# A change to a kernel

A Trainium2 kernel in raw Bass. Each change is traced through the code before it is run; then its result is given, and at the end why.

## The inputs

From the reference program:

~~~python
kernel_name = 'mk_conv_preact_d1_conv_nchw768_a461b6'
_drawn_inputs = setup_inputs
def setup_inputs(seed: int = 0):
    np.random.seed(seed)
    _w = jnp.asarray
    def _rec_inputs():
        import jax
        import jax.numpy as jnp
        _gk = jax.random.key(seed)
        x = -0.0001538 + 1 * jax.random.normal(jax.random.fold_in(_gk, 1), (8, 768, 32, 32), jnp.float32)
        return x
    x = _rec_inputs()
    def _L0_conv_setup():
        import jax, jax.numpy as jnp
        import numpy as np
        HEADS = 12
        key = jax.random.key(seed)
        ks = jax.random.split(key, 5)
        B, C, H, W = (8, 768, 32, 32)
        s = 1.0 / np.sqrt(C)
        x = jax.random.normal(ks[0], (B, C, H, W), dtype=jnp.float32)
        Wq = jax.random.normal(ks[1], (C, C), dtype=jnp.float32) * s
        Wk = jax.random.normal(ks[2], (C, C), dtype=jnp.float32) * s
        Wv = jax.random.normal(ks[3], (C, C), dtype=jnp.float32) * s
        Wp = jax.random.normal(ks[4], (C, C), dtype=jnp.float32) * s
        return {'x': x, 'Wq': Wq, 'Wk': Wk, 'Wv': Wv, 'Wp': Wp}
    _L0_conv_all = _L0_conv_setup()
    _L0_conv_in = {k: v for k, v in _L0_conv_all.items() if k in ('Wq', 'Wk', 'Wv', 'Wp', )}
    del _L0_conv_all
    return {
        "x": x,
        "L0_conv_Wq": _L0_conv_in["Wq"],
        "L0_conv_Wk": _L0_conv_in["Wk"],
        "L0_conv_Wv": _L0_conv_in["Wv"],
        "L0_conv_Wp": _L0_conv_in["Wp"],
    }
def setup_inputs(seed=0):
    import zlib
    import numpy as np
    out = dict(_drawn_inputs(seed))
    spreads = {}
    factors = {}
    for name, (base, spread) in spreads.items():
        noise = np.random.default_rng([zlib.crc32(name.encode()), seed]).standard_normal(out[name].shape)
        drawn = base * np.exp(spread * noise) if base else spread * noise
        out[name] = jnp.asarray(drawn.astype(out[name].dtype))
    for name, factor in factors.items():
        out[name] = (out[name] * factor).astype(out[name].dtype)
    return out
~~~

## The kernel

This version passes the check below. Parts that the changes do not touch are left out, as marked.

~~~python
from contextlib import ExitStack
import concourse.bass as bass
from concourse import mybir
F32 = mybir.dt.float32
F32R = mybir.dt.float32r
I32 = mybir.dt.int32
ALU = mybir.AluOpType
ACT = mybir.ActivationFunctionType
AX = mybir.AxisListType
P = 128
BANK = 512
HEADS = 12
GROUPS = 32
EPS = 1e-5
def f32(ap):
    return ap.bitcast(F32)
class Shapes:
    def __init__(self, x):
        self.B, self.C, self.N = x.shape
        self.KT = self.C // P
        self.DH = self.C // HEADS
        self.HALVES = self.N // BANK
        self.MT = self.N // P
        self.NH = self.B * HEADS
def project_phase(nc, S, x, weights, ident_in, avg_in, wp_dram, q_dram, k_dram, v_dram, psum):
    B, C, N, KT, DH = S.B, S.C, S.N, S.KT, S.DH
    TP = 3
    WG = KT * KT // TP
    VC = C // 2
    VH = VC // DH
    NT = BANK // P
    RING = 4
    PER_HALF = 2 * KT + 2 * NT
    NCH = C * N // P // BANK
    assert PER_HALF % RING == 0
    with ExitStack() as ctx:
        def sb(name, shape, dt=F32):
            return ctx.enter_context(nc.sbuf_tensor(name, shape, dt))
        def sem(name):
            return ctx.enter_context(nc.semaphore(name))
# ... lines 41 to 56 left out
        spread = sb("spread", [P, 1])
# ... lines 58 to 80 left out
        group_done = sem("group_done")
        hi_done = sem("hi_done")
        lo_done = sem("lo_done")
        stored = [sem(f"stored{r}") for r in range(RING)]
        x_v = x.rearrange("b (p k) n -> b p k n", k=KT)
        CHAIN = 5 + 3 * 4 + 1
        NEXT_AT = (0, 2)
        STATS_AT, AGGREGATE_AT = 11, 17
        def known(n):
            return isinstance(n, int)
        def wait(eng, s, n):
            if not (known(n) and n <= 0):
                eng.wait_ge(s, n)
        STORES = [sum(2 if g < 2 * KT else 1 for g in range(r, PER_HALF, RING)) for r in range(RING)]
        def stored_before(unit, g):
            r = g % RING
            return 16 * (unit * STORES[r] + sum(2 if h < 2 * KT else 1 for h in range(r, g, RING)))
# ... lines 98 to 102 left out
        def prepared(half, g):
            kt = g - NEXT_AT[half]
            return kt if 0 <= kt < KT else None
# ... lines 106 to 317 left out
def attend_phase(nc, S, x, wp_dram, q_dram, k_dram, v_dram, o_dram, recip_dram, out, psum):
    B, C, N, KT, DH, MT, NH = S.B, S.C, S.N, S.KT, S.DH, S.MT, S.NH
    SLOTS = 3
    PARTS = 4
    RING = 3
    BODY = KT
    LAG = HEADS + 1
    SCALE = float(DH) ** -0.5
    SUMS_AT, OUT_AT = 2, 4
    OUT_STEPS = MT - OUT_AT
    assert BODY % SLOTS == 0 and (SLOTS * MT * 2) % RING == 0 and MT == 8 and HEADS == 2 * KT
    scores = psum[:, 0:RING, :]
    rows = psum[:, 3:5, :].rearrange("p a n -> p (a n)")
    heads = psum[:, 5:7, :].rearrange("p a n -> p (a n)")
    small = psum[:, 7, :]
    with ExitStack() as ctx:
        def sb(name, shape, dt=F32):
            return ctx.enter_context(nc.sbuf_tensor(name, shape, dt))
        def sem(name):
            return ctx.enter_context(nc.semaphore(name))
        q = sb("q", [P, SLOTS, N], F32R)
        k = sb("k", [P, SLOTS, N], F32R)
        q_m = sb("q_m", [P, SLOTS, N], F32R)
        k_m = sb("k_m", [P, SLOTS, N], F32R)
        v = sb("v", [P, SLOTS, MT, P], F32R)
        p_all = sb("p_all", [P, 2, N])
        p_hi = sb("p_hi", [P, PARTS, N], F32R)
        p_lo = sb("p_lo", [P, PARTS, N], F32R)
        sums = sb("sums", [P, SLOTS, N])
        neg_max = sb("neg_max", [P, SLOTS, MT], F32R)
        recip = sb("recip", [P, MT])
        recip_all = sb("recip_all", [DH, N])
        low_half = sb("low_half", [DH, N])
        o = sb("o", [DH, N])
        o_hi = sb("o_hi", [DH, N], F32R)
        o_lo = sb("o_lo", [DH, N], F32R)
        one = sb("one", [P, 1])
        wp = sb("wp", [P, 2, KT, C], F32R)
        a = sb("a", [P, KT, 2, BANK], F32R)
        y = sb("y", [P, 2, BANK])
        wp_in = sem("wp_in")
        qk_in = [sem(f"qk_in{s}") for s in range(SLOTS)]
# ... lines 360 to 363 left out
        max_done = sem("max_done")
        s_ready = sem("s_ready")
        exp_done = sem("exp_done")
        hi_done = sem("p_hi_done")
        lo_done = sem("p_lo_done")
        added = sem("added")
        pv_done = sem("pv_done")
        sums_ready = sem("sums_ready")
        recip_done = sem("recip_done")
        recip_out = sem("recip_out")
        recip_in = sem("recip_in")
        low_done = sem("low_done")
        un_done = sem("un_done")
        o_done = sem("o_done")
        o_hi_done = sem("o_hi_done")
        o_lo_done = sem("o_lo_done")
        o_hi_out = sem("o_hi_out")
        o_lo_out = sem("o_lo_out")
        a_in = [sem(f"a_in{t}") for t in range(KT)]
        x_in = [sem(f"res_in{r}") for r in range(2)]
        group_done = sem("out_group_done")
        y_done = sem("y_done")
        y_out = [sem(f"y_out{r}") for r in range(2)]
        def known(n):
            return isinstance(n, int)
        def wait(eng, s, n):
            if not (known(n) and n <= 0):
                eng.wait_ge(s, n)
        def all_heads(eng, head):
            for g in range(LAG + BODY):
                head(g, g % BODY, g >= LAG)
            with eng.Fori(LAG // BODY + 1, (NH - 1) // BODY) as u:
                for j in range(BODY):
                    head(u * BODY + (j + 1), (j + 1) % BODY, True, u=u, j=j)
            for g in range((NH - 1) // BODY * BODY + 1, NH):
                head(g, g % BODY, True)
        assert LAG % BODY == 1 and LAG // BODY == 2
        def turn(g, ring, u, j):
            return g // ring if u is None else u * (BODY // ring) + (j + 1) // ring
        SETS = 1 + 3 * SLOTS
        block = ctx.enter_context(nc.Block())
        @block.sync
        def _(sp):
            def load(g, e, before):
                wait(sp, s_ready, before * MT * 2)
                ch = bass.ds(g * DH, DH)
                for dst, src in ((q[0:DH], q_dram[0]), (k[0:DH], k_dram[0]), (q[DH:P], q_dram[1]), (k[DH:P], k_dram[0]),
                                 (q_m[0:DH], q_dram[0]), (k_m[0:DH], k_dram[1])):
                    sp.dma_start(f32(dst[:, e, :]), src[ch, :]).then_inc(qk_in[e], 16)
                wait(sp, pv_done, before * MT)
                sp.dma_start(f32(v[:, e, :, :]), v_dram[bass.ds(g, 1)].rearrange("a p m d -> (a p) m d")).then_inc(v_in[e], 16)
            def maxima(g, e):
                sp.wait_ge(max_done, (g + 1) * MT)
                sp.dma_start(f32(q_m[DH:DH + 1, e, :]).rearrange("a (p t) -> a p t", t=MT),
                             f32(neg_max[:, e, :])).then_inc(max_in, 16)
            def head(g, m, b, hb, last=False):
                group = not (known(b) and b * HEADS + hb < LAG)
                if not (known(b) and b * HEADS + hb + 2 >= NH):
                    load(g + 2, (m + 2) % SLOTS, g)
                if not (known(g) and g < 2):
                    store_head(g - 2)
                if group and not (known(g) and g == LAG):
                    store_group(g - LAG - 1, *where(b, hb - 1))
                if group:
                    load_group(g - LAG, *where(b, hb))
                if not (known(g) and g == 0):
                    spread(g - 1)
                if not (known(g) and g == NH - 1):
                    maxima(g + 1, (m + 1) % SLOTS)
            def where(b, hb):
                n = hb - 1
                return (b - 1, n // KT, n % KT) if n >= 0 else (b - 2, 1, n + KT)
            def place(t, b, half, ot):
                return t[bass.ds(b, 1), ot * P:(ot + 1) * P, half * BANK:(half + 1) * BANK].rearrange("a p n -> (a p) n")
            def store_group(n, b, half, ot):
                sp.wait_ge(y_done, n + 1)
                sp.dma_start(place(out, b, half, ot), y[:, ot % 2, :]).then_inc(y_out[ot % 2], 16)
            def load_group(n, b, half, ot):
                if ot == 0:
                    sp.wait_ge(o_hi_out, (b + 1) * (HEADS * 16))
                    sp.wait_ge(o_lo_out, (b + 1) * (HEADS * 16))
                    for kt in range(KT):
                        sp.dma_start(f32(a[:, kt, :, :]), o_dram[:, bass.ds(b * C + kt * P, P), half * BANK:(half + 1) * BANK]
                                     .rearrange("s p n -> p s n")).then_inc(a_in[kt], 16)
                r = ot % 2
                before = b * HEADS // 2 + half * (KT // 2) + ot // 2 if known(b) else b * (HEADS // 2) + (half * (KT // 2) + ot // 2)
                wait(sp, y_out[r], 16 * before)
                sp.dma_start(y[:, r, :], place(x, b, half, ot)).then_inc(x_in[r], 16)
            def spread(g):
                sp.wait_ge(recip_done, g + 1)
                sp.dma_start(recip_dram[0], recip[:]).then_inc(recip_out, 16)
                sp.wait_ge(recip_out, 16 * (g + 1))
                sp.dma_start(recip_all[:], recip_dram[0:1].rearrange("a p t -> a (p t)").broadcast_to([DH, N])).then_inc(recip_in, 16)
            def store_head(g):
                ch = bass.ds(g * DH, DH)
                sp.wait_ge(o_hi_done, g + 1)
                sp.dma_start(o_dram[0, ch, :], f32(o_hi[:])).then_inc(o_hi_out, 16)
                sp.wait_ge(o_lo_done, g + 1)
                sp.dma_start(o_dram[1, ch, :], f32(o_lo[:])).then_inc(o_lo_out, 16)
            load(0, 0, 0)
# ... lines 464 to 478 left out
            store_head(NH - 2)
            store_group(NH - LAG - 1, *where(B - 1, HEADS - 1))
            load_group(NH - LAG, *where(B, 0))
            spread(NH - 1)
            store_head(NH - 1)
            for hb in range(1, HEADS + 1):
                store_group((B - 1) * HEADS + hb - 2, *where(B, hb - 1))
                load_group((B - 1) * HEADS + hb - 1, *where(B, hb))
            store_group(NH - 1, *where(B, HEADS))
            for r in range(2):
                sp.wait_ge(y_out[r], 16 * NH // 2)
        @block.gpsimd
        def _(pool):
            def add(g, e, t):
                if t == 1:
                    wait(pool, sums_ready, g - SLOTS + 1)
                pool.wait_ge(exp_done, (g * MT + t + 1) * 2)
                if t > 1:
                    pool.wait_ge(added, g * (MT - 1) + t - 1)
                if t == 6:
                    wait(pool, o_done, g)
                first = p_all[:, 0, :] if t == 1 else sums[:, e, :]
                pool.tensor_tensor(sums[:, e, :], first, p_all[:, t % 2, :], ALU.add).then_inc(added, 1)
            def divide(g, adds):
                pool.wait_ge(added, adds)
                pool.wait_ge(recip_in, 16 * (g + 1))
                pool.wait_ge(un_done, g + 1)
                pool.tensor_tensor(o[:], o[:], recip_all[:], ALU.mult).then_inc(o_done, 1)
            def head(g, m, groups, u=None, j=None):
                for t in range(MT):
                    if t:
                        add(g, m % SLOTS, t)
                    if not (known(g) and g == 0):
                        if t == 5:
                            divide(g - 1, g * (MT - 1) + 5)
            all_heads(pool, head)
            divide(NH - 1, NH * (MT - 1))
        @block.tensor
        def _(pe):
            PRODUCTS = [(kt, wpart, apart) for kt in range(KT) for wpart, apart in ((0, 0), (0, 1), (1, 0))]
            PER_STEP = -(-len(PRODUCTS) // OUT_STEPS)
            def scores_by_query(g, e, t, count):
                if count is not None:
                    pe.wait_ge(qk_in[e], 96 * count)
                wait(pe, max_done, g * MT + t)
                queries = q[:, e, :].rearrange("p (n t) -> p t n", t=MT)[:, t, :]
                for h in range(2):
                    mm = pe.matmul(rows[:, h * BANK:(h + 1) * BANK], queries, k[:, e, h * BANK:(h + 1) * BANK],
                                   start=True, stop=True)
                mm.then_inc(rows_ready, 1)
            def scores_by_key(g, e, t):
                if t == 0:
                    pe.wait_ge(max_in, 16 * (g + 1))
                for h in range(2):
                    n = (g * MT + t) * 2 + h
                    r = ((e * MT + t) * 2 + h) % RING
                    cols, keys = slice(h * BANK, (h + 1) * BANK), slice(t * P, (t + 1) * P)
                    wait(pe, exp_done, n - RING + 1)
                    pe.matmul(scores[:, r, :], k[:, e, keys], q[:, e, cols], start=True, stop=False)
                    pe.matmul(scores[:, r, :], k_m[:, e, keys], q_m[:, e, cols], start=False,
                              stop=True).then_inc(s_ready, 1)
            def values(g, e, t, count=None):
                pe.wait_ge(lo_done, g * MT + t + 1)
                if t == 0:
                    wait(pe, un_done, g)
                    pe.wait_ge(v_in[e], 16 * count)
                r = t % PARTS
                for h in range(2):
                    cols = slice(h * BANK, (h + 1) * BANK)
                    pe.matmul(heads[:, cols], v[:, e, t, :], p_hi[:, r, cols], start=(t == 0), stop=False)
                    mm = pe.matmul(heads[:, cols], v[:, e, t, :], p_lo[:, r, cols], start=False, stop=(t == MT - 1))
                mm.then_inc(pv_done, 1)
            def add_up(g, e):
                pe.wait_ge(added, (g + 1) * (MT - 1))
                wait(pe, y_done, g - LAG + 1)
                for t in range(MT):
                    queries = sums[:, e, :].rearrange("p (n t) -> p t n", t=MT)[:, t, :]
                    mm = pe.matmul(small[:, t:t + 1], queries, one[:, 0:1], start=True, stop=True)
                mm.then_inc(sums_ready, 1)
            def output(bank, ot, products, count):
                for kt, wpart, apart in products:
                    first = (kt, wpart, apart) == PRODUCTS[0]
                    final = (kt, wpart, apart) == PRODUCTS[-1]
                    if ot == 0 and (wpart, apart) == (0, 0):
                        pe.wait_ge(a_in[kt], 16 * count)
                    mm = pe.matmul(bank, wp[:, wpart, kt, ot * P:(ot + 1) * P], a[:, kt, apart, :], start=first, stop=final)
                    if final:
                        mm.then_inc(group_done, 1)
# ... lines 567 to 569 left out
            def head(g, m, groups, u=None, j=None):
                e, nxt, prev = m % SLOTS, (m + 1) % SLOTS, (m - 1) % SLOTS
                first, last = known(g) and g == 0, known(g) and g == NH - 1
                for t in range(MT):
                    scores_by_key(g, e, t)
                    if not last and t < MT - 1:
                        count = None
                        if t == 0:
                            count = (g + 1) // SLOTS + 1 if u is None else u * (BODY // SLOTS) + ((j + 2) // SLOTS + 1)
                        scores_by_query(g + 1, nxt, t if t <= 3 else t + 1, count)
                    if t < 2 and not first:
                        values(g - 1, prev, MT - 2 + t)
                    if t == SUMS_AT and not first:
                        add_up(g - 1, prev)
                    if t == 3:
                        values(g, e, 0, turn(g, SLOTS, u, j) + 1)
                    if t > 2:
                        values(g, e, t - 2)
                    if t == 3 and not last:
                        scores_by_query(g + 1, nxt, 4, None)
                    if groups and t >= OUT_AT:
                        if t == OUT_AT:
                            pe.wait_ge(recip_done, g)
                            if known(g) and g == LAG or u is not None and j == 0:
                                pe.wait_ge(wp_in, 32)
                        ot = (m - 1) % BODY
                        i = (t - OUT_AT) * PER_STEP
                        count = None if ot else (g - LAG) // KT + 1 if u is None else u - 1
                        output(small, ot, PRODUCTS[i:i + PER_STEP], count)
# ... lines 599 to 601 left out
            add_up(NH - 1, (NH - 1) % SLOTS)
            pe.wait_ge(recip_done, NH)
            for n in range(NH - LAG, NH):
                wait(pe, y_done, n - 1 if n > NH - LAG else n)
                output(psum[:, 7 if n % 2 else 0, :], n % KT, PRODUCTS, n // KT + 1)
        @block.scalar
        def _(act):
            def take_low(g):
                act.wait_ge(pv_done, (g + 1) * MT)
                wait(act, un_done, g)
                act.copy(low_half[:], heads[DH:P, :]).then_inc(low_done, 1)
            def high_out(g):
                act.wait_ge(o_done, g + 1)
                wait(act, o_hi_out, 16 * g)
                act.copy(o_hi[:], o[:]).then_inc(o_hi_done, 1)
            def head(g, m, groups, u=None, j=None):
                begins = known(g) and g == 0
                for t in range(MT):
                    n = g * MT + t
                    if t == 2 and not begins:
                        take_low(g - 1)
                    wait(act, added, g * (MT - 1) + (t - 2 if t > 2 else t - 1))
                    wait(act, lo_done, n - 1)
                    for h in range(2):
                        r = ((m % SLOTS * MT + t) * 2 + h) % RING
                        act.wait_ge(s_ready, 2 * n + h + 1)
                        act.activation(p_all[:, t % 2, h * BANK:(h + 1) * BANK], scores[:, r, :], ACT.Exp,
                                       scale=SCALE).then_inc(exp_done, 1)
                    act.wait_ge(exp_done, 2 * n + 2)
                    wait(act, pv_done, n - PARTS + 1)
                    act.copy(p_hi[:, t % PARTS, :], p_all[:, t % 2, :]).then_inc(hi_done, 1)
                    if not begins:
                        if t == 7:
                            high_out(g - 1)
            all_heads(act, head)
            take_low(NH - 1)
            high_out(NH - 1)
        @block.vector
        def _(dve):
            def row_max(g, e, t):
                dve.wait_ge(rows_ready, g * MT + t + 1)
                if t == 0:
                    wait(dve, max_in, 16 * (g - SLOTS + 1))
                dve.tensor_reduce(neg_max[:, e, t:t + 1], rows, AX.X, ALU.max, negate=True).then_inc(max_done, 1)
            def low_part(g, t):
                n = g * MT + t
                dve.wait_ge(hi_done, n + 1)
                dve.tensor_tensor(p_lo[:, t % PARTS, :], p_all[:, t % 2, :], f32(p_hi[:, t % PARTS, :]),
                                  ALU.subtract).then_inc(lo_done, 1)
            def take_head(g):
                dve.wait_ge(low_done, g + 1)
                wait(dve, o_hi_done, g)
                wait(dve, o_lo_done, g)
                dve.tensor_tensor(o[:], heads[0:DH, :], low_half[:], ALU.add).then_inc(un_done, 1)
            def low_out(g):
                dve.wait_ge(o_hi_done, g + 1)
                wait(dve, o_lo_out, 16 * g)
                dve.tensor_tensor(o_lo[:], o[:], f32(o_hi[:]), ALU.subtract).then_inc(o_lo_done, 1)
            def reciprocals(g):
                dve.wait_ge(sums_ready, g + 1)
                wait(dve, recip_out, 16 * g)
                dve.reciprocal(recip[:], small[:, 0:MT]).then_inc(recip_done, 1)
            def add_x(n, r, count, bank=small):
                dve.wait_ge(group_done, n + 1)
                dve.wait_ge(x_in[r], 16 * count)
                dve.tensor_tensor(y[:, r, :], bank, y[:, r, :], ALU.add).then_inc(y_done, 1)
            dve.memset(one[:], 1.0).then_inc(set_done, 1)
            for e in range(SLOTS):
                dve.memset(f32(q_m[DH:P, e, :]), 0.0).then_inc(set_done, 1)
                dve.memset(f32(k_m[DH:P, e, :]), 0.0).then_inc(set_done, 1)
            dve.wait_ge(set_done, 1 + 2 * SLOTS)
            for e in range(SLOTS):
                dve.memset(f32(k_m[DH:DH + 1, e, :]), 1.0).then_inc(set_done, 1)
            for t in range(MT):
                row_max(0, 0, t)
            def head(g, m, groups, u=None, j=None):
                begins, last = known(g) and g == 0, known(g) and g == NH - 1
                nxt = (m + 1) % SLOTS
                for t in range(MT):
                    if t == SUMS_AT + 1 and not begins:
                        reciprocals(g - 1)
                    if not last and t < MT - 1:
                        row_max(g + 1, nxt, t if t <= 3 else t + 1)
                    if t == 2 and not begins:
                        take_head(g - 1)
                    low_part(g, t)
                    if t == 3 and not last:
                        row_max(g + 1, nxt, 4)
                    if t == 0 and not (known(g) and g < 2):
                        low_out(g - 2)
                    if t == 0 and not (known(g) and g <= LAG):
                        n, r = g - LAG - 1, m % 2
                        add_x_when(n, r, g, u, j)
            def add_x_when(n, r, g, u, j):
                if u is not None:
                    add_x(n, r, u * (BODY // 2) + ((j - LAG) // 2 + 1))
                else:
                    add_x(n, r, n // 2 + 1)
            all_heads(dve, head)
            low_out(NH - 2)
            take_head(NH - 1)
            add_x(NH - LAG - 1, (NH - LAG - 1) % 2, (NH - LAG - 1) // 2 + 1)
            reciprocals(NH - 1)
            low_out(NH - 1)
            for n in range(NH - LAG, NH):
                add_x(n, n % 2, n // 2 + 1, psum[:, 7 if n % 2 else 0, :])
def build(nc, x, wq, wk, wv, wp, ident_in, avg_in, scratch, out):
    S = Shapes(x)
    assert S.C % P == 0 and S.N == 2 * BANK and 2 * S.DH == P and (S.C // GROUPS) % S.KT == 0
    q_dram, k_dram, v_dram, o_dram, wp_dram, recip_dram = scratch
    with nc.psum_tensor("psum", [P, 8, BANK], F32) as psum:
        project_phase(nc, S, x, (wp, wq, wk, wv), ident_in, avg_in, wp_dram, q_dram, k_dram, v_dram, psum)
        attend_phase(nc, S, x, wp_dram, q_dram, k_dram, v_dram, o_dram, recip_dram, out, psum)
def kernel(x, L0_conv_Wq, L0_conv_Wk, L0_conv_Wv, L0_conv_Wp):
# ... lines 716 to 729 left out
    args = [nc.dram_tensor("in_" + n, a.shape, F32, kind="ExternalInput").ap() for n, a in arrays.items()]
# ... lines 731 to 734 left out
    scratch = [nc.dram_tensor(n, s, F32, kind="Internal").ap() for n, s in shapes.items()]
    out = nc.dram_tensor("out", (Bn, Cn, Nn), F32, kind="ExternalOutput").ap()
# ... lines 737 to 740 left out
~~~

## The check

Each version is built for the chip and then run in the instruction-level simulator with its race detector on. The run must end, and the outputs must be finite and agree with the reference within bounds. A version can fail by a data race, a semaphore race, a deadlock, NaN or inf, wrong values, a read of memory that it has not written, or a refusal by the build. The simulator fills memory that was never written with NaN and refuses most reads of bytes that still belong to an earlier tile.

## Change 1, to the kernel above

~~~diff
--- before.py
+++ after.py
@@ -321,10 +321,12 @@
     PARTS = 4
     RING = 3
     BODY = KT
-    LAG = HEADS + 1
+    EXPS = 3
+    LAG = HEADS + 3
     SCALE = float(DH) ** -0.5
-    SUMS_AT, OUT_AT = 2, 4
-    OUT_STEPS = MT - OUT_AT
+    OUT_BY_STEP = (2, 2, 5, 0, 2, 2, 2, 3)
+    EARLY = 4
+    assert sum(OUT_BY_STEP) == 3 * KT and (SLOTS * MT) % EXPS == 0
     assert BODY % SLOTS == 0 and (SLOTS * MT * 2) % RING == 0 and MT == 8 and HEADS == 2 * KT
     scores = psum[:, 0:RING, :]
     rows = psum[:, 3:5, :].rearrange("p a n -> p (a n)")
@@ -340,21 +342,21 @@
         q_m = sb("q_m", [P, SLOTS, N], F32R)
         k_m = sb("k_m", [P, SLOTS, N], F32R)
         v = sb("v", [P, SLOTS, MT, P], F32R)
-        p_all = sb("p_all", [P, 2, N])
+        p_all = sb("p_all", [P, EXPS, N])
         p_hi = sb("p_hi", [P, PARTS, N], F32R)
         p_lo = sb("p_lo", [P, PARTS, N], F32R)
         sums = sb("sums", [P, SLOTS, N])
         neg_max = sb("neg_max", [P, SLOTS, MT], F32R)
         recip = sb("recip", [P, MT])
         recip_all = sb("recip_all", [DH, N])
-        low_half = sb("low_half", [DH, N])
-        o = sb("o", [DH, N])
+        o = sb("o", [DH, 2, N])
         o_hi = sb("o_hi", [DH, N], F32R)
         o_lo = sb("o_lo", [DH, N], F32R)
         one = sb("one", [P, 1])
         wp = sb("wp", [P, 2, KT, C], F32R)
         a = sb("a", [P, KT, 2, BANK], F32R)
         y = sb("y", [P, 2, BANK])
+        a_last = [(q, k)[kt // SLOTS][:, kt % SLOTS, :].rearrange("p (s n) -> p s n", s=2) for kt in range(KT)]
         wp_in = sem("wp_in")
         qk_in = [sem(f"qk_in{s}") for s in range(SLOTS)]
         v_in = [sem(f"v_in{s}") for s in range(SLOTS)]
@@ -377,11 +379,10 @@
         o_done = sem("o_done")
         o_hi_done = sem("o_hi_done")
         o_lo_done = sem("o_lo_done")
-        o_hi_out = sem("o_hi_out")
-        o_lo_out = sem("o_lo_out")
+        o_out = sem("o_out")
         a_in = [sem(f"a_in{t}") for t in range(KT)]
         x_in = [sem(f"res_in{r}") for r in range(2)]
-        group_done = sem("out_group_done")
+        kt_done = sem("out_kt_done")
         y_done = sem("y_done")
         y_out = [sem(f"y_out{r}") for r in range(2)]
         def known(n):
@@ -390,63 +391,76 @@
             if not (known(n) and n <= 0):
                 eng.wait_ge(s, n)
         def all_heads(eng, head):
-            for g in range(LAG + BODY):
+            for g in range(PEELED):
                 head(g, g % BODY, g >= LAG)
-            with eng.Fori(LAG // BODY + 1, (NH - 1) // BODY) as u:
+            with eng.Fori(PEELED // BODY, NH // BODY - 1) as u:
                 for j in range(BODY):
-                    head(u * BODY + (j + 1), (j + 1) % BODY, True, u=u, j=j)
-            for g in range((NH - 1) // BODY * BODY + 1, NH):
+                    head(u * BODY + j, j, True, u=u)
+            for g in range(NH - BODY, NH):
                 head(g, g % BODY, True)
-        assert LAG % BODY == 1 and LAG // BODY == 2
-        def turn(g, ring, u, j):
-            return g // ring if u is None else u * (BODY // ring) + (j + 1) // ring
+        PEELED = (LAG // BODY + 1) * BODY
+        assert NH % BODY == 0 and PEELED >= LAG + 3
+        def turn(g, ring, u, m):
+            return g // ring if u is None else u * (BODY // ring) + m // ring
+        def exps(e, t):
+            return (e * MT + t) % EXPS
+        DIVIDE_AT, HIGH_AT = 3, 5
         SETS = 1 + 3 * SLOTS
         block = ctx.enter_context(nc.Block())
         @block.sync
         def _(sp):
-            def load(g, e, before):
+            def load(g, e, before, stored=None):
                 wait(sp, s_ready, before * MT * 2)
                 ch = bass.ds(g * DH, DH)
                 for dst, src in ((q[0:DH], q_dram[0]), (k[0:DH], k_dram[0]), (q[DH:P], q_dram[1]), (k[DH:P], k_dram[0]),
-                                 (q_m[0:DH], q_dram[0]), (k_m[0:DH], k_dram[1])):
+                                 (q_m[0:DH], q_dram[0])):
                     sp.dma_start(f32(dst[:, e, :]), src[ch, :]).then_inc(qk_in[e], 16)
+                if stored is not None:
+                    sp.wait_ge(o_out, stored)
+                sp.dma_start(f32(k_m[0:DH, e, :]), k_dram[1, ch, :]).then_inc(qk_in[e], 16)
                 wait(sp, pv_done, before * MT)
                 sp.dma_start(f32(v[:, e, :, :]), v_dram[bass.ds(g, 1)].rearrange("a p m d -> (a p) m d")).then_inc(v_in[e], 16)
             def maxima(g, e):
                 sp.wait_ge(max_done, (g + 1) * MT)
                 sp.dma_start(f32(q_m[DH:DH + 1, e, :]).rearrange("a (p t) -> a p t", t=MT),
                              f32(neg_max[:, e, :])).then_inc(max_in, 16)
-            def head(g, m, b, hb, last=False):
-                group = not (known(b) and b * HEADS + hb < LAG)
-                if not (known(b) and b * HEADS + hb + 2 >= NH):
-                    load(g + 2, (m + 2) % SLOTS, g)
-                if not (known(g) and g < 2):
-                    store_head(g - 2)
-                if group and not (known(g) and g == LAG):
+            def head(g, m, b, hb):
+                number = b * HEADS + hb if known(b) else None
+                if number is None or number >= 2:
+                    spread(g - 2)
+                if number is None or number > LAG:
                     store_group(g - LAG - 1, *where(b, hb - 1))
-                if group:
-                    load_group(g - LAG, *where(b, hb))
-                if not (known(g) and g == 0):
-                    spread(g - 1)
-                if not (known(g) and g == NH - 1):
+                if number is None or number >= LAG:
+                    load_x(*where(b, hb))
+                if number is None or number >= 3:
+                    store_head(g - 3)
+                begins = (hb + 1 - LAG) % KT == 0 and (number is None or number + 1 >= LAG)
+                if number is None or number + 2 < NH:
+                    load(g + 2, (m + 2) % SLOTS, g, (where(b, hb + 1)[0] + 1) * (HEADS * 32) if begins else None)
+                if begins:
+                    for kt in range(EARLY):
+                        load_a(a, g - LAG, *where(b, hb + 1)[:2], kt)
+                if number is None or number < NH - 1:
                     maxima(g + 1, (m + 1) % SLOTS)
+                if begins:
+                    for kt in range(EARLY, KT):
+                        load_a(a, g - LAG, *where(b, hb + 1)[:2], kt)
             def where(b, hb):
-                n = hb - 1
+                n = hb - (LAG - HEADS)
                 return (b - 1, n // KT, n % KT) if n >= 0 else (b - 2, 1, n + KT)
             def place(t, b, half, ot):
                 return t[bass.ds(b, 1), ot * P:(ot + 1) * P, half * BANK:(half + 1) * BANK].rearrange("a p n -> (a p) n")
             def store_group(n, b, half, ot):
                 sp.wait_ge(y_done, n + 1)
                 sp.dma_start(place(out, b, half, ot), y[:, ot % 2, :]).then_inc(y_out[ot % 2], 16)
-            def load_group(n, b, half, ot):
-                if ot == 0:
-                    sp.wait_ge(o_hi_out, (b + 1) * (HEADS * 16))
-                    sp.wait_ge(o_lo_out, (b + 1) * (HEADS * 16))
-                    for kt in range(KT):
-                        sp.dma_start(f32(a[:, kt, :, :]), o_dram[:, bass.ds(b * C + kt * P, P), half * BANK:(half + 1) * BANK]
-                                     .rearrange("s p n -> p s n")).then_inc(a_in[kt], 16)
+            def load_a(to, n, b, half, kt):
+                wait(sp, kt_done, n * KT + kt + 1)
+                sp.dma_start(f32(to[kt] if isinstance(to, list) else to[:, kt, :, :]),
+                             o_dram[:, bass.ds(b * C + kt * P, P), half * BANK:(half + 1) * BANK]
+                             .rearrange("s p n -> p s n")).then_inc(a_in[kt], 16)
+            def load_x(b, half, ot):
                 r = ot % 2
-                before = b * HEADS // 2 + half * (KT // 2) + ot // 2 if known(b) else b * (HEADS // 2) + (half * (KT // 2) + ot // 2)
+                before = b * (HEADS // 2) + (half * (KT // 2) + ot // 2)
                 wait(sp, y_out[r], 16 * before)
                 sp.dma_start(y[:, r, :], place(x, b, half, ot)).then_inc(x_in[r], 16)
             def spread(g):
@@ -457,9 +471,9 @@
             def store_head(g):
                 ch = bass.ds(g * DH, DH)
                 sp.wait_ge(o_hi_done, g + 1)
-                sp.dma_start(o_dram[0, ch, :], f32(o_hi[:])).then_inc(o_hi_out, 16)
+                sp.dma_start(o_dram[0, ch, :], f32(o_hi[:])).then_inc(o_out, 16)
                 sp.wait_ge(o_lo_done, g + 1)
-                sp.dma_start(o_dram[1, ch, :], f32(o_lo[:])).then_inc(o_lo_out, 16)
+                sp.dma_start(o_dram[1, ch, :], f32(o_lo[:])).then_inc(o_out, 16)
             load(0, 0, 0)
             load(1, 1, 0)
             sp.wait_ge(set_done, SETS)
@@ -476,15 +490,26 @@
                     head(b * HEADS + hb, hb % BODY, b, hb)
             for hb in range(HEADS):
                 head((B - 1) * HEADS + hb, hb % BODY, B - 1, hb)
+            spread(NH - 2)
+            store_group(NH - LAG - 1, *where(B, -1))
+            load_x(*where(B, 0))
+            store_head(NH - 3)
+            sp.wait_ge(s_ready, NH * MT * 2)
+            sp.wait_ge(o_out, (NH - 2) * 32)
+            for kt in range(KT - 1):
+                load_a(a_last, -LAG, B - 1, 0, kt)
+            spread(NH - 1)
             store_head(NH - 2)
-            store_group(NH - LAG - 1, *where(B - 1, HEADS - 1))
-            load_group(NH - LAG, *where(B, 0))
-            spread(NH - 1)
             store_head(NH - 1)
-            for hb in range(1, HEADS + 1):
-                store_group((B - 1) * HEADS + hb - 2, *where(B, hb - 1))
-                load_group((B - 1) * HEADS + hb - 1, *where(B, hb))
-            store_group(NH - 1, *where(B, HEADS))
+            sp.wait_ge(o_out, NH * 32)
+            load_a(a_last, -LAG, B - 1, 0, KT - 1)
+            for hb in range(1, LAG):
+                store_group(NH + hb - LAG - 1, *where(B, hb - 1))
+                load_x(*where(B, hb))
+                if hb == LAG - HEADS:
+                    for kt in range(KT):
+                        load_a(a, NH - HEADS - 1, B - 1, 1, kt)
+            store_group(NH - 1, *where(B, LAG - 1))
             for r in range(2):
                 sp.wait_ge(y_out[r], 16 * NH // 2)
         @block.gpsimd
@@ -495,31 +520,30 @@
                 pool.wait_ge(exp_done, (g * MT + t + 1) * 2)
                 if t > 1:
                     pool.wait_ge(added, g * (MT - 1) + t - 1)
-                if t == 6:
-                    wait(pool, o_done, g)
-                first = p_all[:, 0, :] if t == 1 else sums[:, e, :]
-                pool.tensor_tensor(sums[:, e, :], first, p_all[:, t % 2, :], ALU.add).then_inc(added, 1)
-            def divide(g, adds):
+                if t == DIVIDE_AT + 1:
+                    wait(pool, o_done, g - 1)
+                first = p_all[:, exps(e, 0), :] if t == 1 else sums[:, e, :]
+                pool.tensor_tensor(sums[:, e, :], first, p_all[:, exps(e, t), :], ALU.add).then_inc(added, 1)
+            def divide(g, m, adds):
                 pool.wait_ge(added, adds)
                 pool.wait_ge(recip_in, 16 * (g + 1))
                 pool.wait_ge(un_done, g + 1)
-                pool.tensor_tensor(o[:], o[:], recip_all[:], ALU.mult).then_inc(o_done, 1)
-            def head(g, m, groups, u=None, j=None):
-                for t in range(MT):
-                    if t:
-                        add(g, m % SLOTS, t)
-                    if not (known(g) and g == 0):
-                        if t == 5:
-                            divide(g - 1, g * (MT - 1) + 5)
+                pool.tensor_tensor(o[:, m % 2, :], o[:, m % 2, :], recip_all[:], ALU.mult).then_inc(o_done, 1)
+            def head(g, m, groups, u=None):
+                for t in range(1, MT):
+                    add(g, m % SLOTS, t)
+                    if t == DIVIDE_AT and not (known(g) and g < 2):
+                        divide(g - 2, m, g * (MT - 1) + t)
             all_heads(pool, head)
-            divide(NH - 1, NH * (MT - 1))
+            divide(NH - 2, NH - 2, NH * (MT - 1))
+            divide(NH - 1, NH - 1, NH * (MT - 1))
         @block.tensor
         def _(pe):
             PRODUCTS = [(kt, wpart, apart) for kt in range(KT) for wpart, apart in ((0, 0), (0, 1), (1, 0))]
-            PER_STEP = -(-len(PRODUCTS) // OUT_STEPS)
             def scores_by_query(g, e, t, count):
                 if count is not None:
                     pe.wait_ge(qk_in[e], 96 * count)
+                    wait(pe, recip_done, g - 2)
                 wait(pe, max_done, g * MT + t)
                 queries = q[:, e, :].rearrange("p (n t) -> p t n", t=MT)[:, t, :]
                 for h in range(2):
@@ -537,7 +561,7 @@
                     pe.matmul(scores[:, r, :], k[:, e, keys], q[:, e, cols], start=True, stop=False)
                     pe.matmul(scores[:, r, :], k_m[:, e, keys], q_m[:, e, cols], start=False,
                               stop=True).then_inc(s_ready, 1)
-            def values(g, e, t, count=None):
+            def values(g, e, t, count=None, beside=None):
                 pe.wait_ge(lo_done, g * MT + t + 1)
                 if t == 0:
                     wait(pe, un_done, g)
@@ -546,96 +570,113 @@
                 for h in range(2):
                     cols = slice(h * BANK, (h + 1) * BANK)
                     pe.matmul(heads[:, cols], v[:, e, t, :], p_hi[:, r, cols], start=(t == 0), stop=False)
+                    if beside:
+                        beside(2 * h)
                     mm = pe.matmul(heads[:, cols], v[:, e, t, :], p_lo[:, r, cols], start=False, stop=(t == MT - 1))
-                mm.then_inc(pv_done, 1)
-            def add_up(g, e):
-                pe.wait_ge(added, (g + 1) * (MT - 1))
-                wait(pe, y_done, g - LAG + 1)
-                for t in range(MT):
-                    queries = sums[:, e, :].rearrange("p (n t) -> p t n", t=MT)[:, t, :]
-                    mm = pe.matmul(small[:, t:t + 1], queries, one[:, 0:1], start=True, stop=True)
-                mm.then_inc(sums_ready, 1)
-            def output(bank, ot, products, count):
-                for kt, wpart, apart in products:
+                    if h == 1:
+                        mm.then_inc(pv_done, 1)
+                    if beside:
+                        beside(2 * h + 1)
+            def add_up(g, e, t, maxima):
+                if t == 0:
+                    pe.wait_ge(added, (g + 1) * (MT - 1))
+                    pe.wait_ge(max_done, maxima)
+                queries = sums[:, e, :].rearrange("p (n t) -> p t n", t=MT)[:, t, :]
+                mm = pe.matmul(rows[:, t:t + 1], queries, one[:, 0:1], start=True, stop=True)
+                if t == MT - 1:
+                    mm.then_inc(sums_ready, 1)
+            def output(bank, of, ot, products, count, beside=None):
+                for i, (kt, wpart, apart) in enumerate(products):
                     first = (kt, wpart, apart) == PRODUCTS[0]
                     final = (kt, wpart, apart) == PRODUCTS[-1]
                     if ot == 0 and (wpart, apart) == (0, 0):
                         pe.wait_ge(a_in[kt], 16 * count)
-                    mm = pe.matmul(bank, wp[:, wpart, kt, ot * P:(ot + 1) * P], a[:, kt, apart, :], start=first, stop=final)
-                    if final:
-                        mm.then_inc(group_done, 1)
+                    mm = pe.matmul(bank, wp[:, wpart, kt, ot * P:(ot + 1) * P], of[kt][:, apart, :], start=first, stop=final)
+                    if wpart:
+                        mm.then_inc(kt_done, 1)
+                    if beside:
+                        beside(i)
+            a_of = [a[:, kt, :, :] for kt in range(KT)]
             pe.wait_ge(set_done, SETS)
             for t in range(MT):
                 scores_by_query(0, 0, t, 1 if t == 0 else None)
-            def head(g, m, groups, u=None, j=None):
+            def head(g, m, groups, u=None):
                 e, nxt, prev = m % SLOTS, (m + 1) % SLOTS, (m - 1) % SLOTS
                 first, last = known(g) and g == 0, known(g) and g == NH - 1
                 for t in range(MT):
                     scores_by_key(g, e, t)
                     if not last and t < MT - 1:
-                        count = None
-                        if t == 0:
-                            count = (g + 1) // SLOTS + 1 if u is None else u * (BODY // SLOTS) + ((j + 2) // SLOTS + 1)
-                        scores_by_query(g + 1, nxt, t if t <= 3 else t + 1, count)
+                        scores_by_query(g + 1, nxt, t if t <= 3 else t + 1, turn(g + 1, SLOTS, u, m + 1) + 1 if t == 0 else None)
                     if t < 2 and not first:
                         values(g - 1, prev, MT - 2 + t)
-                    if t == SUMS_AT and not first:
-                        add_up(g - 1, prev)
+                    beside = beside_out = None
+                    if t == MT - 1 and not first:
+                        at = (g + 1 if last else g + 2) * MT
+                        beside = lambda i: add_up(g - 1, prev, i, at)
                     if t == 3:
-                        values(g, e, 0, turn(g, SLOTS, u, j) + 1)
+                        values(g, e, 0, turn(g, SLOTS, u, m) + 1)
                     if t > 2:
-                        values(g, e, t - 2)
+                        values(g, e, t - 2, beside=beside)
                     if t == 3 and not last:
                         scores_by_query(g + 1, nxt, 4, None)
-                    if groups and t >= OUT_AT:
-                        if t == OUT_AT:
-                            pe.wait_ge(recip_done, g)
-                            if known(g) and g == LAG or u is not None and j == 0:
+                    done = 4 if beside else 0
+                    if groups and OUT_BY_STEP[t]:
+                        if t == 0:
+                            wait(pe, y_done, g - LAG)
+                            if known(g) and g == LAG:
                                 pe.wait_ge(wp_in, 32)
-                        ot = (m - 1) % BODY
-                        i = (t - OUT_AT) * PER_STEP
-                        count = None if ot else (g - LAG) // KT + 1 if u is None else u - 1
-                        output(small, ot, PRODUCTS[i:i + PER_STEP], count)
+                        i = sum(OUT_BY_STEP[:t])
+                        output(small, a_of, (m - LAG) % BODY, PRODUCTS[i:i + OUT_BY_STEP[t]],
+                               turn(g, KT, u, m) - LAG // KT + 1,
+                               beside=(lambda i: add_up(g - 1, prev, 4 + i, at)) if beside else None)
+                        done += OUT_BY_STEP[t]
+                    if beside:
+                        for i in range(done, MT):
+                            add_up(g - 1, prev, i, at)
             all_heads(pe, head)
             values(NH - 1, (NH - 1) % SLOTS, MT - 2)
             values(NH - 1, (NH - 1) % SLOTS, MT - 1)
-            add_up(NH - 1, (NH - 1) % SLOTS)
-            pe.wait_ge(recip_done, NH)
             for n in range(NH - LAG, NH):
                 wait(pe, y_done, n - 1 if n > NH - LAG else n)
-                output(psum[:, 7 if n % 2 else 0, :], n % KT, PRODUCTS, n // KT + 1)
+                output(psum[:, 7 if n % 2 else 0, :], a_last if NH - HEADS <= n < NH - KT else a_of,
+                       n % KT, PRODUCTS, n // KT + 1)
+                if n == NH - LAG:
+                    pe.wait_ge(recip_done, NH - 1)
+                    for t in range(MT):
+                        add_up(NH - 1, (NH - 1) % SLOTS, t, NH * MT)
         @block.scalar
         def _(act):
-            def take_low(g):
+            def take_low(g, m):
                 act.wait_ge(pv_done, (g + 1) * MT)
-                wait(act, un_done, g)
-                act.copy(low_half[:], heads[DH:P, :]).then_inc(low_done, 1)
-            def high_out(g):
+                wait(act, o_hi_done, g - 1)
+                wait(act, o_lo_done, g - 1)
+                act.copy(o[:, m % 2, :], heads[DH:P, :]).then_inc(low_done, 1)
+            def high_out(g, m):
                 act.wait_ge(o_done, g + 1)
-                wait(act, o_hi_out, 16 * g)
-                act.copy(o_hi[:], o[:]).then_inc(o_hi_done, 1)
-            def head(g, m, groups, u=None, j=None):
-                begins = known(g) and g == 0
+                wait(act, o_out, 32 * g)
+                act.copy(o_hi[:], o[:, m % 2, :]).then_inc(o_hi_done, 1)
+            def head(g, m, groups, u=None):
                 for t in range(MT):
                     n = g * MT + t
-                    if t == 2 and not begins:
-                        take_low(g - 1)
-                    wait(act, added, g * (MT - 1) + (t - 2 if t > 2 else t - 1))
-                    wait(act, lo_done, n - 1)
+                    if t == 2 and not (known(g) and g == 0):
+                        take_low(g - 1, m - 1)
+                    back = t - EXPS
+                    wait(act, added, g * (MT - 1) + (max(back, 1) if back >= 0 else back + 1))
+                    wait(act, lo_done, n - EXPS + 1)
                     for h in range(2):
                         r = ((m % SLOTS * MT + t) * 2 + h) % RING
                         act.wait_ge(s_ready, 2 * n + h + 1)
-                        act.activation(p_all[:, t % 2, h * BANK:(h + 1) * BANK], scores[:, r, :], ACT.Exp,
+                        act.activation(p_all[:, exps(m % SLOTS, t), h * BANK:(h + 1) * BANK], scores[:, r, :], ACT.Exp,
                                        scale=SCALE).then_inc(exp_done, 1)
                     act.wait_ge(exp_done, 2 * n + 2)
                     wait(act, pv_done, n - PARTS + 1)
-                    act.copy(p_hi[:, t % PARTS, :], p_all[:, t % 2, :]).then_inc(hi_done, 1)
-                    if not begins:
-                        if t == 7:
-                            high_out(g - 1)
+                    act.copy(p_hi[:, t % PARTS, :], p_all[:, exps(m % SLOTS, t), :]).then_inc(hi_done, 1)
+                    if t == HIGH_AT and not (known(g) and g < 2):
+                        high_out(g - 2, m)
             all_heads(act, head)
-            take_low(NH - 1)
-            high_out(NH - 1)
+            take_low(NH - 1, NH - 1)
+            high_out(NH - 2, NH - 2)
+            high_out(NH - 1, NH - 1)
         @block.vector
         def _(dve):
             def row_max(g, e, t):
@@ -643,26 +684,24 @@
                 if t == 0:
                     wait(dve, max_in, 16 * (g - SLOTS + 1))
                 dve.tensor_reduce(neg_max[:, e, t:t + 1], rows, AX.X, ALU.max, negate=True).then_inc(max_done, 1)
-            def low_part(g, t):
+            def low_part(g, e, t):
                 n = g * MT + t
                 dve.wait_ge(hi_done, n + 1)
-                dve.tensor_tensor(p_lo[:, t % PARTS, :], p_all[:, t % 2, :], f32(p_hi[:, t % PARTS, :]),
+                dve.tensor_tensor(p_lo[:, t % PARTS, :], p_all[:, exps(e, t), :], f32(p_hi[:, t % PARTS, :]),
                                   ALU.subtract).then_inc(lo_done, 1)
-            def take_head(g):
+            def take_head(g, m):
                 dve.wait_ge(low_done, g + 1)
-                wait(dve, o_hi_done, g)
-                wait(dve, o_lo_done, g)
-                dve.tensor_tensor(o[:], heads[0:DH, :], low_half[:], ALU.add).then_inc(un_done, 1)
-            def low_out(g):
+                dve.tensor_tensor(o[:, m % 2, :], heads[0:DH, :], o[:, m % 2, :], ALU.add).then_inc(un_done, 1)
+            def low_out(g, m):
                 dve.wait_ge(o_hi_done, g + 1)
-                wait(dve, o_lo_out, 16 * g)
-                dve.tensor_tensor(o_lo[:], o[:], f32(o_hi[:]), ALU.subtract).then_inc(o_lo_done, 1)
+                wait(dve, o_out, 32 * g)
+                dve.tensor_tensor(o_lo[:], o[:, m % 2, :], f32(o_hi[:]), ALU.subtract).then_inc(o_lo_done, 1)
             def reciprocals(g):
                 dve.wait_ge(sums_ready, g + 1)
                 wait(dve, recip_out, 16 * g)
-                dve.reciprocal(recip[:], small[:, 0:MT]).then_inc(recip_done, 1)
+                dve.reciprocal(recip[:], rows[:, 0:MT]).then_inc(recip_done, 1)
             def add_x(n, r, count, bank=small):
-                dve.wait_ge(group_done, n + 1)
+                dve.wait_ge(kt_done, (n + 1) * KT)
                 dve.wait_ge(x_in[r], 16 * count)
                 dve.tensor_tensor(y[:, r, :], bank, y[:, r, :], ALU.add).then_inc(y_done, 1)
             dve.memset(one[:], 1.0).then_inc(set_done, 1)
@@ -674,37 +713,32 @@
                 dve.memset(f32(k_m[DH:DH + 1, e, :]), 1.0).then_inc(set_done, 1)
             for t in range(MT):
                 row_max(0, 0, t)
-            def head(g, m, groups, u=None, j=None):
-                begins, last = known(g) and g == 0, known(g) and g == NH - 1
-                nxt = (m + 1) % SLOTS
+            def head(g, m, groups, u=None):
+                e, nxt = m % SLOTS, (m + 1) % SLOTS
+                first, last = known(g) and g == 0, known(g) and g == NH - 1
                 for t in range(MT):
-                    if t == SUMS_AT + 1 and not begins:
-                        reciprocals(g - 1)
+                    if t == 2 and not first:
+                        take_head(g - 1, m - 1)
                     if not last and t < MT - 1:
                         row_max(g + 1, nxt, t if t <= 3 else t + 1)
-                    if t == 2 and not begins:
-                        take_head(g - 1)
-                    low_part(g, t)
+                    if t == MT - 1 and not (known(g) and g < 2):
+                        low_out(g - 2, m)
+                    low_part(g, e, t)
                     if t == 3 and not last:
                         row_max(g + 1, nxt, 4)
-                    if t == 0 and not (known(g) and g < 2):
-                        low_out(g - 2)
-                    if t == 0 and not (known(g) and g <= LAG):
-                        n, r = g - LAG - 1, m % 2
-                        add_x_when(n, r, g, u, j)
-            def add_x_when(n, r, g, u, j):
-                if u is not None:
-                    add_x(n, r, u * (BODY // 2) + ((j - LAG) // 2 + 1))
-                else:
-                    add_x(n, r, n // 2 + 1)
+                if not first:
+                    reciprocals(g - 1)
+                if groups:
+                    add_x(g - LAG, (m - LAG) % 2, (g - LAG) // 2 + 1 if u is None else u * (BODY // 2) + ((m - LAG) // 2 + 1))
             all_heads(dve, head)
-            low_out(NH - 2)
-            take_head(NH - 1)
-            add_x(NH - LAG - 1, (NH - LAG - 1) % 2, (NH - LAG - 1) // 2 + 1)
-            reciprocals(NH - 1)
-            low_out(NH - 1)
+            take_head(NH - 1, NH - 1)
+            low_out(NH - 2, NH - 2)
             for n in range(NH - LAG, NH):
                 add_x(n, n % 2, n // 2 + 1, psum[:, 7 if n % 2 else 0, :])
+                if n == NH - LAG:
+                    reciprocals(NH - 1)
+                if n == NH - HEADS - 1:
+                    low_out(NH - 1, NH - 1)
 def build(nc, x, wq, wk, wv, wp, ident_in, avg_in, scratch, out):
     S = Shapes(x)
     assert S.C % P == 0 and S.N == 2 * BANK and 2 * S.DH == P and (S.C // GROUPS) % S.KT == 0
~~~

### Trace

1. Hunks in order.
- Constants: EXPS=3, LAG=15, OUT_BY_STEP sums to 18, EARLY=4.
- Buffers: `p_all` gets 3 slots, `o` 2 slots, `low_half` goes, `a_last` aliases `q`/`k`.
- Semaphores: `o_out` replaces `o_hi_out`/`o_lo_out`; `kt_done` replaces `group_done`.
- `all_heads`: PEELED=18, loop u=3..14, tail 90..95.
- SP: new order in `head`; `load_a` waits `kt_done`; `load` waits `o_out`; new tail.
- Pool: `divide(g-2)` at t=3.
- PE: `add_up` writes `rows` (bank 3) at t=7, interleaved; `output` spread over all steps but t=3; new tail.
- ACT: `take_low` writes `o` slot; `high_out(g-2)` at t=5.
- DVE: `reciprocals` reads `rows`; `add_x` at head end; new tail.
Sizes: KT=6, MT=8, NH=96. The SP prologue is partly left out and is not guessed at.

2. `o_out` counts. ACT `high_out(g)` waits `32*g` before overwriting `o_hi`. Can the stores of head g add early? The first needs `o_hi_done >= g+1`, which follows that wait, so 32g is the full count of heads below g. DVE `low_out(g)` waits the same 32g after `o_hi_done >= g+1`. The hi store of head g can then be in flight, but ACT had already seen 32g before it incremented `o_hi_done`, so the value was met earlier. SP head g=14 (b=1, hb=2): `begins` since (3-15)%6=0, `where(1,3)`=(0,0,0), wait 384. SP has issued `store_head` up to 11, that is 12 heads, 384. At g=20 the wait is again 384 while the count stands higher; SP passed 384 earlier. The tail waits 94·32 and 96·32 each equal all stores issued so far.

3. `kt_done` and `a`. One increment per kt (`wpart` = 1), six per group. `load_a(a, g-LAG, …)` at g=14 has n=-1, count kt-5 ≤ 0, skipped. At g=20, n=5, it waits 31+kt, the last read of `a[kt]` in group 5 (ot=5). PE count `turn(g,KT)-2+1`: g=15 gives 1, g=21 (u=3, m=3) gives 2, matching loads at g=14, 20. With OUT_BY_STEP, kt0..2 finish by t=2 and kt3 at t=5. SP head 20 needs kt3 before `maxima(21)`, which PE needs only at head 21, t=0. `max_done` 176 completes at PE head 20 t=6 independently of SP, so no cycle forms.

4. Bank 3, sums. `add_up(…, t=0)` waits `max_done >= (g+2)*8`, all row maxima of head g+1, so DVE has finished with `rows`. For DVE, `row_max(g+1,7)` sits at t=6, before `low_out` at t=7. Without groups `done`=4 and the loop issues 4..7; with groups, 4+3=7 and the loop issues 7. The next writer, `scores_by_query(g+2,…)` at head g+1 t=0, waits `recip_done >= g`, which is `reciprocals(g-1)`, the reader just fed. Each `start=True` clears bits only in bank 3; per the Trainium skill, PSUM — Partial Sum Buffer, the clear covers the bank holding the output, so open groups in banks 5, 6, 7 are untouched. In the tail `pe.wait_ge(recip_done, NH - 1)` precedes `add_up(95)`.

5. Bank 7. Group n opens at t=0 after `y_done >= g-LAG` = n, i.e. `add_x(n-1)`, issued at the end of DVE head g-1. `add_x(n)` waits `(n+1)*6`. Tail: n=81 uses bank 7 after `y_done` 81; n=82 uses bank 0, after PE waited `lo_done` 768, which follows the last exp; n=83 waits 82, `add_x(81)`. Both banks alternate under `n - 1`.

6. `p_all` ring. Tile n uses slot n%3 (24%3=0). Overwrite at t needs tile n-3 released. t=3: tile 0, read by add t=1, wait 7g+1. t=7: tile 4, 7g+4. t=0: previous head tile 5, wait 7g-2 = 7(g-1)+5. t=2: tile 7, 7g. `lo_done >= n-2` covers `low_part(n-3)` and through `hi_done` the ACT copy.

7. `o` slots. `take_low(h)` writes slot h%2, last used by head h-2, and waits `o_hi_done`, `o_lo_done >= h-1`. At ACT head g t=2, h=g-1, head g-3 finished in head g-1 (ACT t=5, DVE t=7). BODY is even, so m%2 = g%2. `take_head` waits `low_done`, `divide` waits `un_done`, `high_out` waits `o_done`. Bank reads: ACT reads partitions 64–127, DVE after it. `values(g,0)` waits `un_done >= g`. For the first heads, `take_low(g)` follows `pv_done`. Operands: ACT copy partition shift and DVE with one PSUM input match the old forms, one SBUF input at partition 0.

8. `recip` and `recip_all`. `reciprocals(g)` waits `recip_out >= 16g`, from `spread(g-1)` in SP head g+1, first item; DVE issues it at the end of head g+1. `spread(g)` overwrites `recip_all`, read by `divide(g-1)` in Pool head g+1 t=3. Is that ordered? `spread(g)` waits `recip_done g+1` ← `sums_ready` ← `add_up(g)` at PE head g+1 t=7, which waits `added >= 7(g+1)`, from Pool head g, besides `max_done`. That alone does not cover it. But PE earlier passed `scores_by_key(g+1,7)`'s `exp_done` wait: h=1 needs 16G+13 (G=g+1), the first exp of tile 6, whose ACT wait is `added >= 7G+3`, add t=3, which precedes the divide. That falls one short.

9. Other chains for step 8. DVE before `reciprocals(g)` runs `low_out(G-2)` = `low_out(g-1)` at t=7, waiting `o_hi_done >= g`, which follows `high_out(g-1)`'s wait `o_done >= g`, i.e. `divide(g-1)`. `recip_done` is incremented after that wait, so the order holds. Tail: `spread(95)` needs `reciprocals(95)`, issued after `low_out(94)`, which follows `divide(94)`. `recip_dram` rewrite follows `recip_in` through the same divide.

10. Slot loads. `load(g+2)` overwrites slot of head g-1 after `s_ready >= 16g` and `pv_done >= 8g`. `maxima(g+1)` writes `q_m` row 64 of slot of g-2, after that wait. `max_in` has one DMA in flight at a time: `maxima(g+1)` needs `max_done`, which follows PE's wait on the previous. `sums` slot: add t=1 waits `sums_ready >= g-2`, `add_up(g-3)`.

11. SP liveness. Head g: `spread(g-2)` (DVE end of g-1), `store_group(g-16)` (same point), `store_head(g-3)` (DVE g-1 t=7), `pv_done 8g` (PE head g t=1). PE head g needs `max_in` for g from SP head g-1 and `qk_in` for g+1, also SP head g-1. `high_out(g-2)` needs `store_head(g-3)` in SP head g, ahead of `load`. `add_x(g-15)` needs `load_x` of SP head g. All point backwards.

12. Tail and `a_last`. Loads into `q`/`k` follow `s_ready >= 1536`; kt 0..4 are heads 84..93, stored by 94·32; kt 5 after 96·32. Counts on `a_in`: loads at g=14…92 give 14, n=84 wants 15, n=90 wants 16. Could 15 mix with the 14th load? Group 78 consumed all of it by head 93, t=6, before `s_ready` 1536. The 16th waits `kt_done` of group 83 only: `83*6+kt+1`. It is issued at hb=3 after `store_group(83)`? hb=3 gives `store_group(96+3-16)` = 83, needing `y_done` 84. PE starts group 84 after `y_done` 83 and waits `a_in[kt] >= 240`; nothing makes SP hold the 16th load until PE passes those waits. SP does not wait on `a_in` either. Nothing above shows that the `a_last` load for kt=5, issued shortly before, has landed when the 16th load on `a_in[5]` is issued; if it has not, 240 can be filled by either. The Trainium skill, DMA: Bandwidth & Descriptors, warns of exactly this when two DMAs share one semaphore. `load_x` at hb=3 waits `y_out` for group 82, not `a_in`.

13. Weighing. No deadlock or bank conflict was found. The one doubt left is step 12: nothing orders the increments of the 16th load after PE's wait for 240 on `a_in[kt]`, and whether they follow those of the 15th load was not shown. The forecast is a semaphore race in the tail; a data race on `a_last` would follow from it.

Verdict before the run: it fails with a semaphore race (chance of passing: 22 in 100).

### Result

The version deadlocked.

~~~text
DeadlockException: Deadlock detected!
simulate(): machine quiescent with 6 timeline(s) still parked — deadlock:
  Core 0: SP waits for DVE, DVE waits for SP.
  The program has branches, so an instruction said to be still to come may never run.
  Core 0: SP is stuck at I-6500 (DMACopy, kernel.py:476): o_lo_done (Sem148) is 95 and must be >= 96. DVE I-16962 (TensorTensor, kernel.py:698) would add 1, but comes 4 instructions after I-16956, where DVE is stuck.
  Core 0: DVE is stuck at I-16956 (TensorTensor, kernel.py:706): res_in0 (Sem156) is 656 and must be >= 672. SP I-6506 (DMACopy, kernel.py:465) would add 16, but comes 3 instructions after I-6500, where SP is stuck; 6 more instructions would add to it.
  Core 0: ACT is stuck at I-17005 (EventSemaphore, just after kernel.py:657): barrier_Pool_Activation_PE_DVE_SP_release (Sem97) is 0 and must be >= 1. PL I-17014 (EventSemaphore) would add 4, but comes 1 instruction after I-17013, where PL is stuck.
  Core 0: PE is stuck at I-12319 (EventSemaphore, just before kernel.py:594): y_done (Sem159) is 82 and must be >= 83. DVE I-16956 (TensorTensor, kernel.py:706) would add 1, but DVE is stuck at it; 13 more instructions would add to it.
  Core 0: PL is stuck at I-17013 (EventSemaphore, just after kernel.py:531): barrier_Pool_Activation_PE_DVE_SP_gather (Sem96) is 1 and must be >= 4. SP I-17010 (Drain, just after kernel.py:455) would add 1, but comes 39 instructions after I-6500, where SP is stuck; 2 more instructions would add to it.
~~~

## Trying a fix

SP is at `store_head(95)`, needing `o_lo_done` 96. The DVE tail gives it from `low_out(NH - 1, NH - 1)`, placed after `add_x(83)`, yet DVE is held in `add_x(82)`: `res_in0` is 656, and 672 is 16·42, the count for group 82. That load is `load_x(*where(B, 1))`, after `store_head(NH - 1)` on SP. The guard `if n == NH - HEADS - 1` closes the cycle; PE's `y_done` 83 only follows. With SP's order kept, a repair must run `low_out(95)` before `add_x(82)`. Directly after `reciprocals(95)` every input can arrive, and SP's order with `a_last` stays. Step 12's separate doubt remains: the 16th load on `a_in[kt]` does not follow PE's wait for 240. Letting SP see 240 before issuing it settles this.

~~~diff
--- before.py
+++ after.py
@@ -509,4 +509,5 @@
                 if hb == LAG - HEADS:
                     for kt in range(KT):
+                        sp.wait_ge(a_in[kt], 16 * (NH // KT - 1))
                         load_a(a, NH - HEADS - 1, B - 1, 1, kt)
             store_group(NH - 1, *where(B, LAG - 1))
@@ -738,5 +739,4 @@
                 if n == NH - LAG:
                     reciprocals(NH - 1)
-                if n == NH - HEADS - 1:
                     low_out(NH - 1, NH - 1)
 def build(nc, x, wq, wk, wv, wp, ident_in, avg_in, scratch, out):
~~~

`low_out(95)` now needs only `high_out(95)`, reached through `spread(95)`, `divide(95)` and `store_head(94)`, none of which needs group 82. SP can then finish its stores and issue `load_x` for 82. The new waits for 240 count fifteen loads already issued, so they end and put the sixteenth after them. The new risk is a race elsewhere in the tail that the deadlock hid; the recounted waits show none, so a pass is likely. Chance of passing: 86 in 100.

The patched version passed the check.

The run confirms that the tail completes with both hunks; it tested neither alone, so the `a_in` race is not proven, and nothing was run on a chip. The `low_out` move cures the cycle, giving up its place after `add_x(82)` and `add_x(83)`. The new wait makes SP see the full count of the fifteenth load before it issues the sixteenth on each `a_in[kt]`. SP's tail, or a separate semaphore for `a_last`, could be mended instead.

## Why change 1 failed

Two engines that each run in order must not each hold, behind their own wait, the instruction that the other waits for. Before the change both tails kept to this. SP issued the residual loads of groups 82 and 83 ahead of `store_head(NH - 1)`, and DVE ran `low_out(NH - 1)` before its `add_x` loop, so the last store waited for no later residual load.

Each engine runs its stream in order, so these waits cannot be met on a chip either; it would hang (not run).

The trace in hindsight. Step 11 tested liveness only for `head` in steady state and closed with "All point backwards". Step 12 entered the SP tail but asked only whether the `a_last` and `a` loads are ordered, not whether SP reaches them. It assumed that SP gets to hb=3, without asking who raises `o_lo_done` to 96. Step 9 looked at the DVE tail only up to `reciprocals(95)`. Step 12 also misplaced group 78's last `a_in` wait: the first product of kt=5 has index 15, so with `OUT_BY_STEP` it falls at t=7 of head 93, not t=6; this has no bearing on the fault.

Listing the two tails side by side would have shown it. Step 13's "No deadlock or bank conflict was found" recorded, as to the deadlock, a check that had not reached the epilogues.

The shared `a_in` count in step 12 recounts correctly (14, 15, 16 loads; 240). It lies beyond the point where SP stops, so the failing run could not show it. The patched version adds a wait on it before any run had tested it, so no run shows whether it would have been reported.

To carry over. When a change moves an instruction later in one engine's epilogue, list the epilogues of all engines in program order. For every wait, confirm that its producer is not queued behind a wait that depends on what the waiting engine holds behind its own wait.
